# A change to a kernel

A Trainium2 kernel in raw Bass. Each change is traced through the code before it is run; then its result is given, and at the end why.

## The kernel

This version passes the check below. Parts that the changes do not touch are left out, as marked.

~~~python
from contextlib import ExitStack
import numpy as np
import concourse.bass as bass
from concourse import mybir
F32 = mybir.dt.float32
I32 = mybir.dt.int32
BF16 = mybir.dt.bfloat16
ALU = mybir.AluOpType
ACT = mybir.ActivationFunctionType
AX = mybir.AxisListType
P = 128
D = 128
G = 8
HALF = G // 2
SLOTS = 4
CHUNKS = 4
FIRST_CHUNK = 4
FAR = -1.0e38
# ... lines 19 to 24 stand in the diff
    return ap.to_broadcast(shape)
class Plan:
    def __init__(self, nc, ctx, x, src, edge_attr):
        self.N, self.E = x.shape[0], src.shape[0]
        tiles = -(-self.E // P)
        self.NG = -(-tiles // G)
        self.last_tiles = tiles - (self.NG - 1) * G
        self.TT = self.NG * G
        self.TB = -(-self.TT // P)
# ... lines 34 to 39 stand in the diff
            return ctx.enter_context(nc.sbuf_tensor(name, shape, dt))
        def dram(name, shape):
            return nc.dram_tensor(name, shape, F32, kind="Internal").ap()
        NB, TB, NP, TT = self.NB, self.TB, self.NP, self.TT
        self.banks = [ctx.enter_context(nc.psum_tensor(f"bank{b}", [P, 512], F32)) for b in range(8)]
        self.ident = sb("ident", [P, P])
        self.ident_b = sb("ident_b", [P, P], BF16)
        self.head8, self.head4 = sb("head8", [P, D]), sb("head4", [P, D])
# ... lines 48 to 61 left out
        self.whole_pen = sb("whole_pen", [P, TB * P])
        self.window_i = sb("window_i", [1, TB * P], I32)
        self.tile_last_i = sb("tile_last_i", [P, TB], I32)
# ... lines 65 to 70 stand in the diff
        self.row_tab = dram("row_tab", [2 * TB * P])
        self.gat_tab = dram("gat_tab", [NP, D + 16])
# ... lines 73 to 76 left out
        self.attr_tab = dram("attr_tab", [self.NG * P, G * P])
        self.part_tab = {H: dram(f"part_tab{H}", [TT * P, D + 2 * H]) for H in (8, 4)}
def wait(eng, sem, value):
    if isinstance(value, int) and value <= 0:
        return
    eng.wait_ge(sem, value)
def settle(eng, passed):
    eng.sem_inc(passed, 1)
class Stage:
# ... lines 86 to 90 left out
        self.left = shared["left"]
# ... lines 92 to 100 left out
    def indirect(self, name):
        return self.nc.alloc_semaphore(self.name(name))
# ... lines 103 to 110 left out
    def tensor(self, ctx, name, shape, dt=F32):
        return ctx.enter_context(self.nc.sbuf_tensor(self.name(name), shape, dt))
    def close(self):
        self.shared["left"] = list(self.used.values())
def chain(eng, sem):
    count = [0]
    def link(ins):
        count[0] += 1
        ins.then_inc(sem, 1)
        eng.wait_ge(sem, count[0])
    return link
def setup_graph(nc, pl, sems, x, src, dst, edge_weight, node_vec):
    sem = Stage(nc, sems)
    TB, NB = pl.TB, pl.NB
    E = pl.E
# ... lines 126 to 129 left out
    with ExitStack() as ctx:
        def sb(name, shape, dt=F32):
            return sem.tensor(ctx, name, shape, dt)
# ... lines 133 to 182 left out
        before = sb("before", [P, NB])
# ... lines 184 to 203 left out
        ps = pl.banks
        with nc.Block() as block:
# ... lines 206 to 253 left out
            def _(pool):
# ... lines 255 to 276 left out
                for half, (lo, hi) in enumerate(halves):
                    for b in range(lo, hi):
                        pool.indirect_dma_start(out=found[:, b, :], out_offset=None, in_=pl.dl_tab,
                                                in_offset=bass.IndirectOffsetOnAxis(ap=tb_i[:, b:b + 1], axis=0)
# ... lines 281 to 398 left out
            def _(pe):
                sem.clear_last(pe)
                def shift(bank, vals, n, done):
                    pe.matmul(ps[bank][:, 0:n], shift_m[:, :], vals[:, 0:n], start=True, stop=True)
                    pe.matmul(ps[bank][:, 64:64 + n - 1], corner_m[:, :], vals[:, 0:n - 1], start=True, stop=True
                              ).then_inc(done, 1)
                def prefix(bank, vals, n, done):
                    pe.matmul(ps[bank][:, 0:n], below_m[:, :], vals[:, 0:n], start=True, stop=True)
                    pe.matmul(ps[bank][:, 64:64 + n], ones_m[:, :], vals[:, 0:n], start=True, stop=True
                              ).then_inc(done, 1)
# ... lines 409 to 423 left out
                pe.transpose(ps[3][0:2 * TB, 0:P], tile_rows[:, :], pl.ident[:, :]).then_inc(rows_turned, 1)
                pe.wait_ge(dl_ready, 1)
                for n, tiles in enumerate((src_f, dl[:, :, P:2 * P], last_in_tile, weight)):
                    for half in range(2):
                        wait(pe, turned_used, 2 * n + half - 1)
# ... lines 429 to 438 left out
def edge_sweep(nc, pl, sems, kind, H, tab, q_tab, part_tab, last_rows, scale, w):
    sem = Stage(nc, sems)
    TW = tab.shape[1]
    QW = q_tab.shape[1]
    C = D // H
    R = G * H
    W = D + 2 * H
    NG = pl.NG
# ... lines 447 to 449 left out
    S = SLOTS
    act_builds = kind in ("tconv", "gatv2")
    with ExitStack() as ctx:
        def sb(name, shape, dt=F32):
            return sem.tensor(ctx, name, shape, dt)
# ... lines 455 to 474 left out
        if kind in ("gat", "tconv"):
            attr_t = [sb(f"attr_t{u}", [P, G * P]) for u in range(2 if kind == "gat" else S)]
# ... lines 477 to 483 left out
        small = pl.banks[5]
        alpha_t = small[0:R, 0:P]
# ... lines 486 to 492 stand in the diff
        neg_loaded = [sem(f"neg_loaded{u}") for u in range(S)]
        part_stored = [sem(f"part_stored{u}") for u in range(S)]
# ... lines 495 to 511 left out
        step = sem("score_step")
        STEPS = {"gat": 6, "gatv2": 4}.get(kind, 0)
        if kind in ("gat", "tconv"):
            attr_loaded = [sem(f"attr_loaded{u}") for u in range(S)]
# ... lines 516 to 525 left out
        ring = [(i, i // S, i % S) for i in range(NG + 3)]
        FIRST, LAST = 2 * S, (NG - 3) // S * S
        def bodies(eng, body):
            for i, k, u in ring[:NG + 3]:
                body(i, k, u, i)
        def near(i, k, u, n, d):
            return i + d, k + (u + d) // S, (u + d) % S, n + d
        def tiles_of(n):
# ... lines 534 to 539 stand in the diff
                window = [sp.alloc_register(sem.name(f"window{t}")) for t in range(G)]
                def load(i, k, u, n):
                    if n >= S:
                        wait(sp, q_done, (i - S + 1) * QB)
                    sp.load(window, pl.window_i[0:1, bass.ds(i * G, G)])
                    for t in range(G):
                        first = sp.snap(window[t], min_val=0, max_val=pl.NP)
                        sp.dma_start(qwin[u][:, t, :], q_tab[bass.ds(first, P), :]).then_inc(q_loaded[u], 16)
                    if n >= S:
                        wait(sp, max_done, i - S + 1)
                    marks = pl.neg_tab[bass.ds(i * G, G), :].unsqueeze(1)
                    sp.dma_start(neg[u][:, :], bc(marks, [G, H, 2 * P])).then_inc(neg_loaded[u], 16)
                    if kind == "tconv":
                        sp.dma_start(attr_t[u][:, :], pl.attr_tab[bass.ds(i * P, P), :]).then_inc(attr_loaded[u], 16)
                def load_messages(i, k, u, n):
                    if n >= S:
                        wait(sp, attr_turned, 2 * (i - S + 1))
# ... lines 557 to 567 left out
                    if pl.E > base + full * P:
                        sp.dma_start(attr[u][0:pl.E - base - full * P, full, 64:D],
                                     pl.edge_attr[base + full * P:pl.E, :]).then_inc(attr_loaded[u], 16)
                def store_parts(i, k, u, n):
                    wait(sp, part_copied, (i + 1) * NPAIR)
                    out = part_tab[bass.ds(i * (G * P), G * P), :].rearrange("(t p) w -> p t w", p=P)
                    sp.dma_start(out, part[u][:, :, :]).then_inc(part_stored[u], 16)
                def store_attr(i, k, u, n):
                    wait(sp, attr_copied, 2 * (i + 1))
                    sp.dma_start(pl.attr_tab[bass.ds(i * P, P), :], attr_t[u % 2][:, :]).then_inc(attr_stored[u % 2], 16)
                def body(*g):
# ... lines 579 to 582 left out
                        load_messages(*g)
                    if kind == "gat" and has(n, -3):
# ... lines 585 to 596 stand in the diff
            @block.gpsimd
            def _(pool):
                def gather(i, k, u, n):
                    if n >= S:
                        wait(pool, msg_done, 3 * (i - S + 1))
                    settle(pool, pool_passed)
                    for t in range(tiles_of(n)):
                        pool.indirect_dma_start(out=rows[u][:, t, :], out_offset=None, in_=tab,
                                                in_offset=bass.IndirectOffsetOnAxis(
                                                    ap=pl.src_col[:, i * G + t:i * G + t + 1], axis=0)
                                                ).then_inc(gathered[u], 16)
# ... lines 608 to 619 stand in the diff
                    wait(act, hot_turned, i + 1)
                    act.activation(hot_t[:, :, :], hot_ps[:, 0:G * P].rearrange("p (t e) -> p t e", t=G), ACT.Copy
                                   ).then_inc(hot_copied, 1)
                def cast_hot(i, k, u, n):
                    wait(act, hot_built, i + 1)
                    if n >= S:
                        wait(act, part_done, NPAIR * (i - S + 1))
                    act.activation(hot[u][:, :, :], hot_b[u % 2][:, :, :], ACT.Copy).then_inc(hot_cast, 1)
                def measure(i, k, u, n, half):
# ... lines 629 to 642 left out
                def exps(i, k, u, n):
# ... lines 644 to 646 left out
                    act.activation(prob[:, :], diff[:, :], ACT.Exp, scale=scale).then_inc(exp_done, 1)
                def copy_parts(i, k, u, n, c):
                    if n >= S and c == 0:
                        wait(act, part_stored[u], 16 * k)
# ... lines 651 to 657 left out
                def cosines(i, k, u, n):
                    wait(act, folded, i + 1)
                    if n >= S:
                        wait(act, attr_turned, 2 * (i - S + 1))
# ... lines 662 to 669 left out
                def body(*g):
# ... lines 671 to 692 left out
                    if kind == "gat" and u % 2 == 0:
                        for d in (-2, -1):
                            if has(n, d):
                                folds(*near(*g, d))
# ... lines 697 to 702 stand in the diff
                            measure(i, 0, i, i, half)
                        build_hot(i, 0, i, i)
# ... lines 705 to 708 left out
            def _(pe):
# ... lines 710 to 717 left out
                def spread(i, k, u, n, h):
# ... lines 719 to 731 left out
                                      attr_t[u][:, t * P:(t + 1) * P], w["We"][:, :], start=True, stop=True)
                    for t in range(h * per, (h + 1) * per):
# ... lines 734 to 742 stand in the diff
                    wait(pe, alpha_done, QB * (i + 1))
                    if n >= 1:
                        wait(pe, msg_done, 3 * i)
                    settle(pe, pe_passed)
                    pe.transpose(alpha_t, alpha[:, :, :].rearrange("p t h -> p (t h)"), pl.ident[:, :]
# ... lines 748 to 797 left out
            def _(v):
# ... lines 799 to 805 left out
                def maxima(i, k, u, n):
# ... lines 807 to 817 left out
                    v.tensor_tensor(diff[:, :], alpha_t, seg_max[:, :], ALU.subtract).then_inc(diff_done, 1)
                def stepper(i, done=0):
                    at = [done]
                    def then(ins):
                        at[0] += 1
                        ins.then_inc(step, 1)
                        wait(v, step, i * STEPS + at[0])
# ... lines 825 to 834 left out
                def scores(i, k, u, n, h):
# ... lines 836 to 843 left out
                    if kind == "tconv":
                        e = e_ps[h][:, :].rearrange("p (t d) -> p t d", t=HALF)
                        kv = rows[u][:, t0:t1, :].rearrange("p t (a d) -> p t a d", a=2)
                        v.tensor_tensor(kv, kv, bc(e.unsqueeze(2), [P, HALF, 2, D]), ALU.add).then_inc(e_used, 1)
# ... lines 848 to 860 left out
                def angles(i, k, u, n):
# ... lines 862 to 866 left out
                    then(v.tensor_tensor(rel[:, :], rows[u][:, :, D + H], pl.weight_col[:, bass.ds(i * G, G)], ALU.subtract))
                    then(v.tensor_tensor(ang[:, :, :], bc(rel[:, :].unsqueeze(2), [P, G, 64]),
                                         bc(Wt_ps.unsqueeze(1), [P, G, 64]), ALU.mult))
                    then(v.tensor_tensor(a3, ang[:, :, :], bc(bt_ps.unsqueeze(1), [P, G, 64]), ALU.add))
                    then(v.tensor_scalar(tn, a, float(1 / (2 * np.pi)), MAGIC, ALU.mult, ALU.add))
                    then(v.tensor_scalar(tn, tn, MAGIC, None, ALU.subtract))
                    then(v.scalar_tensor_tensor(a, tn, -TWO_PI_HIGH, a, ALU.mult, ALU.add))
                    if n >= S:
# ... lines 875 to 880 stand in the diff
                    if n >= 2:
                        wait(v, part_done, NPAIR * (i - 1))
                    vals = rows[u][:, :, TW - D:TW] if kind in ("tconv", "mha") else rows[u][:, :, 0:D]
                    p = prob_ps.rearrange("p (t h) -> p t h", h=H)
                    v.tensor_copy(out[:, :, D:D + H], p).then_inc(msg_done, 1)
# ... lines 886 to 891 stand in the diff
                def body(*g):
                    n = g[3]
                    if has(n, -1):
                        maxima(*near(*g, -1))
                    if kind == "gat":
                        if has(n):
                            angles(*g)
                        if n == NG - 1:
                            v.wait_ge(attr_turned, 2 * (NG - S))
                            v.memset(attr[(NG - 1) % S][:, :, 64:D], 0.0).then_inc(tail_zeroed, 1)
# ... lines 902 to 926 left out
                bodies(v, body)
        sem.close()
# ... lines 929 to 947 stand in the diff
        C = D // H
        head = pl.head8 if H == 8 else pl.head4
        part_tab = pl.part_tab[H]
# ... lines 951 to 957 left out
    with ExitStack() as ctx:
        def sb(name, shape, dt=F32):
            return sem.tensor(ctx, name, shape, dt)
        if merge:
            num, den, top = sb("num", [P, NT]), sb("den", [H, NT]), sb("top", [H, NT])
# ... lines 963 to 974 stand in the diff
            first_rows = part_tab.rearrange("(t r) w -> t (r w)", r=P)
            full_tiles = pl.TT // P * P
            own_got = [sem.lasting(f"own_gathered{c}")[0] for c in range(len(chunks))]
            turned_tiles, copied = sem("turned_tiles"), sem("copied")
            args_ready, exps_ready, spread = sem("args_ready"), sem("exps_ready"), sem("spread")
# ... lines 980 to 986 stand in the diff
            W1, b1, W2 = ffn
            PARTS = W1.shape[1] // P
# ... lines 989 to 993 left out
            hidden_ps, ffn_ps = ps[4:6], ps[6:8]
# ... lines 995 to 1035 left out
        def rows_ready(eng, c):
            if gat:
                eng.wait_ge(terms_ready, c + 1)
            else:
                eng.wait_ge(written, chunks[c][1] * len(groups))
        with nc.Block() as block:
            @block.sync
            def _(sp):
# ... lines 1044 to 1068 left out
                    sp.dma_start(t[:, :], a if len(a.shape) == 2 else a.partition_broadcast(P)).then_inc(pieces_loaded, 16)
                if merge:
                    def move_firsts(cols, done, load):
# ... lines 1072 to 1080 stand in the diff
                    move_firsts(W, firsts_loaded, True)
                    sp.wait_ge(firsts_joined, 1)
                    move_firsts(D + H, firsts_stored, False)
                    sp.wait_ge(firsts_stored, 16 * first_dmas)
                n_stored = 0
                for c, (lo, hi) in enumerate(chunks):
# ... lines 1087 to 1107 left out
            def _(pool):
                if merge:
                    gather_last(pool, pl, part_tab, last_rows, last_got, done_blocks, TB)
                    pool.wait_ge(firsts_stored, 16 * first_dmas)
                    for c, (lo, hi) in enumerate(chunks):
                        for b in range(lo, hi):
                            pool.indirect_dma_start(out=own[:, b, :], out_offset=None, in_=part_tab,
                                                    in_offset=bass.IndirectOffsetOnAxis(ap=pl.part_i[:, b:b + 1], axis=0)
                                                    ).then_inc(own_got[c], 16)
                if proj:
                    for c, (lo, hi) in enumerate(chunks):
                        if gat:
                            rows_ready(pool, c)
                        for b in range(lo, hi):
                            if not gat:
                                pool.wait_ge(written, (b + 1) * len(groups))
                            pool.indirect_dma_start(out=q_tab, out_offset=bass.IndirectOffsetOnAxis(
                                ap=pl.compact_i[:, b:b + 1], axis=0), in_=q_rows[:, b, :], in_offset=None
# ... lines 1126 to 1128 left out
            def _(pe):
                sem.clear_last(pe)
                if after == "norm":
                    pe.wait_ge(loaded, 16 * n_loads)
# ... lines 1133 to 1139 stand in the diff
                                ins = pe.transpose(ps[bank + half][0:n_rows, (g - a) * P:(g - a + 1) * P],
# ... lines 1141 to 1147 stand in the diff
                                      stop=True).then_inc(spread, 1)
                    pe.wait_ge(carried, 2)
                    for half, (a, b) in enumerate(HALVES):
                        for g in range(a, b):
# ... lines 1152 to 1158 stand in the diff
                    ins.then_inc(back, 1)
                if proj:
# ... lines 1161 to 1163 left out
                    def turn(b):
                        pe.wait_ge(block_ready, b + 1)
                        wait(pe, turned_copied, b - 1)
                        pe.transpose(in_ps[b % 2][:, 0:P], x_in[:, b, :], pl.ident[:, :]).then_inc(turned, 1)
# ... lines 1168 to 1177 left out
                def ffn_turn(b):
                    wait(pe, ffn_copied, b - 1)
                    pe.transpose(ps[b % 2][:, 0:P], pl.hn[:, b, :], pl.ident[:, :]).then_inc(ffn_turned, 1)
# ... lines 1181 to 1215 left out
            def _(act):
                def tiles():
                    n = 0
                    for to, n_rows, bank in ((num, P, 0), (den, H, 2), (top, H, 4)):
                        for half, (a, b) in enumerate(HALVES):
                            n += 1
                            act.wait_ge(turned_tiles, n)
                            act.activation(to[:, a * P:b * P], ps[bank + half][0:n_rows, 0:(b - a) * P], ACT.Copy
                                           ).then_inc(copied, 1)
                    act.wait_ge(args_ready, 1)
                    act.activation(keep_e[:, :], keep[:, :], ACT.Exp, scale=scale).then_inc(exps_ready, 1)
                    act.activation(take_e[:, :], take[:, :], ACT.Exp, scale=scale).then_inc(exps_ready, 1)
                    act.wait_ge(join_args, 1)
                    act.activation(f_own[:, :, :], d_own[:, :, :], ACT.Exp, scale=scale).then_inc(join_exps, 1)
                    act.activation(f_run[:, :, :], d_run[:, :, :], ACT.Exp, scale=scale).then_inc(join_exps, 1)
# ... lines 1231 to 1236 left out
                def elus(c):
                    lo, hi = chunks[c]
                    act.wait_ge(elu_args, c + 1)
                    act.activation(below[:, 0:hi - lo, :], below[:, 0:hi - lo, :], ACT.Exp).then_inc(elu_exps, 1)
                def ffn_copy(b):
                    act.wait_ge(ffn_turned, b + 1)
                    wait(act, hidden_done, b - 1)
                    act.activation(ffn_t[b % 2][:, :], ps[b % 2][:, 0:P], ACT.Copy).then_inc(ffn_copied, 1)
# ... lines 1245 to 1281 left out
                if after == "ffn":
                    for step in range(len(chunks) + 2):
# ... lines 1284 to 1289 left out
                        if step >= 2:
                            inputs(step - 2)
# ... lines 1292 to 1297 left out
            @block.vector
            def _(v):
# ... lines 1300 to 1327 stand in the diff
                    v.wait_ge(join_exps, 2)
# ... lines 1329 to 1335 stand in the diff
                                             bc(f_run[:, a:b, :].unsqueeze(3), [P, b - a, H, C]), ALU.mult))
                    link(v.tensor_tensor(first[:, :, D:D + H], s_own[:, :, :], s_run[:, :, :], ALU.add))
                    v.tensor_tensor(first[:, :, 0:D], first[:, :, 0:D], carry[:, :, :], ALU.add).then_inc(firsts_joined, 1)
                def join(c):
                    lo, hi = chunks[c]
                    n, s = hi - lo, slice(lo, hi)
                    v.wait_ge(own_got[c], 16 * n * (merges + 1))
# ... lines 1343 to 1428 left out
                if after == "norm":
                    v.wait_ge(cols_loaded, 32)
                    v.tensor_copy(beta_wide[:, :], bc(beta_col[:, :], [P, P])).then_inc(beta_ready, 1)
# ... lines 1432 to 1442 left out
                if after == "ffn":
                    v.wait_ge(vectors_loaded, 16 * len(vectors))
                    link(v.tensor_tensor(pl.x_sb[:, :, :], pl.x_sb[:, :, :], bc(rows[2][:, :].unsqueeze(1), [P, NB, D]), ALU.add))
                    for step in range(len(chunks) + 2):
                        if step < len(chunks):
                            join(step)
                            use(step).then_inc(ffn_ready, 1)
                        if 1 <= step <= len(chunks):
                            feed_forward(step - 1)
                            mean_and_spread(step - 1, pl.x_sb).then_inc(input_ready, 1)
# ... lines 1453 to 1470 left out
def gnn_kernel(nc, a, out):
    sems = {"sets": ([], []), "left": [], "lasting": {}, "stages": 0}
    with ExitStack() as ctx:
# ... lines 1474 to 1481 stand in the diff
        with ExitStack() as c:
            w = {k: tile(c, "gat_" + k, [P, 64]) for k in ("Wt", "bt")}
# ... lines 1484 to 1490 left out
        for n in "12":
            with ExitStack() as c:
                We = tile(c, "We" + n, [P, D])
                stage = dict(proj=conv(n), pieces=[(We, a["L1_gnn_We" + n])])
                if n == "1":
                    node_stage(nc, pl, sems, merge=parts, after="ffn", norm_input=True,
                               vectors=[a["L0_gnn_ln_gamma"], a["L0_gnn_ln_beta"], a["L0_gnn_b2"]],
                               ffn=(a["L0_gnn_W1"], a["L0_gnn_b1"], a["L0_gnn_W2"]), **stage)
                else:
                    node_stage(nc, pl, sems, merge=parts, after="hidden", **stage)
                parts = sweep("tconv", 4, pl.kv_tab, pl.q_tab, 32 ** -0.5, {"We": We})
        w = {k: a[f"L2_gnn_{k}"] for k in ("Wq", "bq", "Wk", "bk", "Wv", "bv", "Wr", "br")}
        node_stage(nc, pl, sems, merge=parts, after="stream", norm_input=True,
# ... lines 1504 to 1508 left out
        for n in "12":
            with ExitStack() as c:
# ... lines 1511 to 1513 left out
                if n == "1":
                    node_stage(nc, pl, sems, merge=parts, after="stream", norm_input=True, **stage)
                else:
                    node_stage(nc, pl, sems, merge=parts, after="norm", vectors=post("1"), **stage)
                parts = sweep("gatv2", 8, pl.xl_tab, pl.q_tab, 1.0, {"att": v})
        node_stage(nc, pl, sems, merge=parts, after="norm_stream", vectors=post("2"), out=out)
# ... lines 1520 to 1533 left out
~~~

## The check

Each version is built for the chip and then run in the instruction-level simulator with its race detector on. The run must end, and the outputs must be finite and agree with the reference within bounds. A version can fail by a data race, a semaphore race, a deadlock, NaN or inf, wrong values, a read of memory that it has not written, or a refusal by the build. The simulator fills memory that was never written with NaN and refuses most reads of bytes that still belong to an earlier tile.

## Change 1, to the kernel above

~~~diff
--- before.py
+++ after.py
@@ -19,6 +19,8 @@
 TINY = 1.0e-9
 EPS = 1.0e-5
 MAGIC = 12582912.0
+MERGE_LAG = 5
+MERGE_STEPS = 13
 TWO_PI_HIGH = 6.28125
 TWO_PI_LOW = float(2 * np.pi - 6.28125)
 def bc(ap, shape):
@@ -34,6 +36,10 @@
         self.NB = -(-self.N // P)
         self.NP = self.NB * P
         self.DL_W = 2 * P + 4
+        self.EARLY = 0
+        while (self.EARLY + 1) * (P // G) + MERGE_LAG + MERGE_STEPS <= self.NG + 3:
+            self.EARLY += 1
+        self.LATE = self.TB - self.EARLY
         self.edge_attr = edge_attr
         assert self.NG >= 16 and x.shape[1] == D
         def sb(name, shape, dt=F32):
@@ -65,6 +71,9 @@
         self.part_i = sb("part_i", [P, NB], I32)
         self.goes_on_pen = sb("goes_on_pen", [P, TB])
         self.has_edges = sb("has_edges", [P, NB])
+        self.num_run = sb("num_run", [P, 1 + P])
+        self.den_run = sb("den_run", [G, 1 + P])
+        self.top_run = sb("top_run", [G, 1 + P])
         self.compact_i = sb("compact_i", [P, NB], I32)
         self.dl_tab = dram("dl_tab", [TB * P, self.DL_W])
         self.neg_tab = dram("neg_tab", [TB * P, 2 * P])
@@ -486,7 +495,23 @@
         fwd = small[0:R, 3 * P:4 * P]
         prob_ps, max_ps = small[:, P:P + R], small[:, P + R:P + 2 * R]
         part_ps = [pl.banks[6], pl.banks[7]]
+        last = sb("last", [P, W])
+        first = sb("first", [P, W])
+        carry = sb("carry", [P, D])
+        num = sb("num", [P, P])
+        den = sb("den", [H, P])
+        keep, take = sb("keep", [H, P]), sb("take", [H, P])
+        den_in = sb("den_in", [P, H])
+        m_run, m_all = sb("m_run", [P, H]), sb("m_all", [P, H])
+        f_own, f_run = sb("f_own", [P, H]), sb("f_run", [P, H])
+        head = pl.head8 if H == 8 else pl.head4
+        turn_ps2 = small[:, 2 * P:3 * P]
         gathered = [sem.indirect(f"gathered{u}") for u in range(S)]
+        block_got = sem.indirect("block_got")
+        firsts_loaded, firsts_stored, firsts_joined = sem("firsts_loaded"), sem("firsts_stored"), sem("firsts_joined")
+        keep_args, keep_exps = sem("keep_args"), sem("keep_exps")
+        join_args, join_exps = sem("join_args"), sem("join_exps")
+        runs_ready, merge_step = sem("runs_ready"), sem("merge_step")
         last_got, passes = sem.lasting("last_gathered")
         done_blocks = (NG - 1) // (P // G)
         q_loaded = [sem(f"q_loaded{u}") for u in range(S)]
@@ -534,6 +559,12 @@
             return pl.last_tiles if n == NG - 1 else G
         def has(n, d=0):
             return 0 <= n + d < NG
+        def merging(n):
+            g, step = divmod(n - MERGE_LAG, P // G)
+            return (g - 1, step) if 1 <= g <= pl.EARLY and step < MERGE_STEPS else (0, -1)
+        def wait_parts(eng, end):
+            for u in range(S):
+                eng.wait_ge(part_stored[u], 16 * len(range(u, end * (P // G), S)))
         with nc.Block() as block:
             @block.sync
             def _(sp):
@@ -585,12 +616,22 @@
                         store_attr(*near(*g, -3))
                     if has(n, -2):
                         store_parts(*near(*g, -2))
+                    b, at = merging(n)
+                    rank0 = part_tab.rearrange("(t r) w -> t (r w)", r=P)[b * P:(b + 1) * P, :]
+                    if at == 0:
+                        wait_parts(sp, b + 1)
+                        wait(sp, firsts_stored, 16 * b)
+                        sp.dma_start(first[:, :], rank0[:, 0:W]).then_inc(firsts_loaded, 16)
+                    if at == MERGE_STEPS - 1:
+                        sp.wait_ge(firsts_joined, 2 * (b + 1))
+                        sp.dma_start(rank0[:, 0:D + H], first[:, 0:D + H]).then_inc(firsts_stored, 16)
                 load(0, 0, 0, 0)
                 load(1, 0, 1, 1)
                 bodies(sp, body)
                 for u in range(S):
                     count = len(range(u, NG, S))
                     sp.wait_ge(part_stored[u], 16 * count)
+                sp.wait_ge(firsts_stored, 16 * pl.EARLY)
                 if kind == "gat":
                     for u in range(2):
                         sp.wait_ge(attr_stored[u], 16 * len(range(u, NG, 2)))
@@ -608,12 +649,18 @@
                 def body(*g):
                     if has(g[3], 2):
                         gather(*near(*g, 2))
+                    b, at = merging(g[3])
+                    if at == 0:
+                        wait_parts(pool, b + 1)
+                        wait(pool, keep_args, b)
+                        pool.indirect_dma_start(out=last[:, :], out_offset=None, in_=part_tab[0:(b + 1) * P * P, :],
+                                                in_offset=bass.IndirectOffsetOnAxis(ap=pl.tile_last_i[:, b:b + 1], axis=0)
+                                                ).then_inc(block_got, 16)
                 gather(0, 0, 0, 0)
                 gather(1, 0, 1, 1)
                 bodies(pool, body)
-                for u in range(S):
-                    pool.wait_ge(part_stored[u], 16 * len(range(u, done_blocks * (P // G), S)))
-                gather_last(pool, pl, part_tab, last_rows, last_got, 0, done_blocks)
+                wait_parts(pool, done_blocks)
+                gather_last(pool, pl, part_tab, last_rows, last_got, pl.EARLY, done_blocks)
             @block.scalar
             def _(act):
                 def copy_hot(i, k, u, n):
@@ -697,6 +744,16 @@
                         for d in (-2, -1):
                             if has(n, d):
                                 cosines(*near(*g, d))
+                    merge(*merging(n - 2))
+                def merge(b, at):
+                    if at == 4:
+                        act.wait_ge(keep_args, b + 1)
+                        act.activation(keep[:, :], keep[:, :], ACT.Exp, scale=scale).then_inc(keep_exps, 1)
+                        act.activation(take[:, :], take[:, :], ACT.Exp, scale=scale).then_inc(keep_exps, 1)
+                    if at == 8:
+                        act.wait_ge(join_args, b + 1)
+                        act.activation(f_own[:, :], f_own[:, :], ACT.Exp, scale=scale).then_inc(join_exps, 1)
+                        act.activation(f_run[:, :], f_run[:, :], ACT.Exp, scale=scale).then_inc(join_exps, 1)
                 if act_builds:
                     for i in range(2):
                         for half in range(2):
@@ -734,9 +791,29 @@
                         ins = pe.matmul(q_ps[h][:, (t - h * per) * QW:(t - h * per + 1) * QW], hot_t[:, t, :],
                                         qwin[u][:, t, :], start=True, stop=True)
                     ins.then_inc(q_done, 1)
+                def merge(b, at):
+                    if at == 2:
+                        pe.wait_ge(block_got, 16 * (b + 1))
+                        pe.transpose(turn_ps2[:, :], last[:, 0:D], pl.ident[:, :])
+                    if at == 3:
+                        pe.transpose(turn_ps2[0:H, :], last[:, D:D + H], pl.ident[:, :])
+                    if at == 4:
+                        pe.transpose(turn_ps2[0:H, :], last[:, D + H:W], pl.ident[:, :])
+                    if at == 6:
+                        pe.wait_ge(keep_exps, 2 * (b + 1))
+                        pe.matmul(turn_ps2[:, :], head[0:H, :], take[:, :], start=True, stop=True)
+                    if at == 7:
+                        pe.matmul(turn_ps2[:, :], head[0:H, :], keep[:, :], start=True, stop=True)
+                    if at == 8:
+                        pe.wait_ge(runs_ready, 2 * (b + 1))
+                        pe.transpose(turn_ps2[:, 0:H], pl.den_run[0:H, 0:P], pl.ident[0:H, 0:H])
+                        pe.transpose(turn_ps2[:, H:2 * H], pl.top_run[0:H, 0:P], pl.ident[0:H, 0:H])
+                    if at == 10:
+                        pe.transpose(turn_ps2[:, :], pl.num_run[:, 0:P], pl.ident[:, :])
                 def turn_probs(i, k, u, n):
                     wait(pe, exp_done, i + 1)
                     settle(pe, pe_passed)
+                    merge(*merging(n))
                     pe.transpose(max_ps, seg_max[:, :], pl.ident[0:R, 0:R])
                     pe.transpose(prob_ps, prob[:, :], pl.ident[0:R, 0:R]).then_inc(prob_turned, 1)
                 def turn_alpha(i, k, u, n):
@@ -875,6 +952,57 @@
                         wait(v, cos_done, i - S + 1)
                     v.scalar_tensor_tensor(ang2[u][:, :, :].rearrange(fl), tn, -TWO_PI_LOW, a, ALU.mult, ALU.add
                                            ).then_inc(angle_done, 1)
+                def merge(b, at):
+                    pen = pl.whole_pen[0:H, b * P:(b + 1) * P]
+                    den_run, top_run = pl.den_run[0:H, :], pl.top_run[0:H, :]
+                    done = [16 * b + {2: 0, 3: 2, 4: 3, 6: 6, 8: 8, 10: 12}.get(at, 0)]
+                    def link(ins):
+                        done[0] += 1
+                        ins.then_inc(merge_step, 1)
+                        v.wait_ge(merge_step, done[0])
+                    if at == 2:
+                        for t, n_rows in ((pl.num_run, P), (pl.den_run, H), (pl.top_run, H)):
+                            if b == 0:
+                                ins = v.memset(t[0:n_rows, 0:1], 0.0)
+                            else:
+                                ins = v.tensor_copy(t[0:n_rows, 0:1], t[0:n_rows, P:P + 1])
+                        link(ins)
+                        link(v.tensor_copy(num[:, :], turn_ps2[:, :]))
+                    if at == 3:
+                        link(v.tensor_copy(den[:, :], turn_ps2[0:H, :]))
+                    if at == 4:
+                        top = turn_ps2[0:H, :]
+                        link(v.tensor_tensor_scan(top_run[:, 1:1 + P], pen, top, top_run[:, 0:1], ALU.add, ALU.max))
+                        link(v.tensor_tensor(keep[:, :], top_run[:, 0:P], pen, ALU.add))
+                        link(v.tensor_tensor(keep[:, :], keep[:, :], top_run[:, 1:1 + P], ALU.subtract))
+                        v.tensor_tensor(take[:, :], top, top_run[:, 1:1 + P], ALU.subtract).then_inc(keep_args, 1)
+                    if at == 6:
+                        v.wait_ge(keep_exps, 2 * (b + 1))
+                        link(v.tensor_tensor(num[:, :], turn_ps2[:, :], num[:, :], ALU.mult))
+                        link(v.tensor_tensor(den[:, :], den[:, :], take[:, :], ALU.mult))
+                        v.tensor_tensor_scan(den_run[:, 1:1 + P], keep[:, :], den[:, :], den_run[:, 0:1], ALU.mult, ALU.add
+                                             ).then_inc(runs_ready, 1)
+                    if at == 7:
+                        v.tensor_tensor_scan(pl.num_run[:, 1:1 + P], turn_ps2[:, :], num[:, :], pl.num_run[:, 0:1],
+                                             ALU.mult, ALU.add).then_inc(runs_ready, 1)
+                    if at == 8:
+                        v.wait_ge(firsts_loaded, 16 * (b + 1))
+                        link(v.tensor_tensor(m_run[:, :], turn_ps2[:, H:2 * H], bc(pl.goes_on_pen[:, b:b + 1], [P, H]), ALU.add))
+                        link(v.tensor_tensor(m_all[:, :], first[:, D + H:W], m_run[:, :], ALU.max))
+                        link(v.tensor_copy(den_in[:, :], turn_ps2[:, 0:H]))
+                        link(v.tensor_tensor(f_own[:, :], first[:, D + H:W], m_all[:, :], ALU.subtract))
+                        v.tensor_tensor(f_run[:, :], m_run[:, :], m_all[:, :], ALU.subtract).then_inc(join_args, 1)
+                    if at == 10:
+                        v.wait_ge(join_exps, 2 * (b + 1))
+                        x = first[:, 0:D].rearrange("p (h c) -> p h c", c=C)
+                        link(v.tensor_tensor(x, x, bc(f_own[:, :].unsqueeze(2), [P, H, C]), ALU.mult))
+                        link(v.tensor_tensor(den_in[:, :], den_in[:, :], f_run[:, :], ALU.mult))
+                        link(v.tensor_tensor(first[:, D:D + H], first[:, D:D + H], f_own[:, :], ALU.mult))
+                        link(v.tensor_tensor(carry[:, :].rearrange("p (h c) -> p h c", c=C),
+                                             turn_ps2[:, :].rearrange("p (h c) -> p h c", c=C),
+                                             bc(f_run[:, :].unsqueeze(2), [P, H, C]), ALU.mult))
+                        v.tensor_tensor(first[:, D:D + H], first[:, D:D + H], den_in[:, :], ALU.add).then_inc(firsts_joined, 1)
+                        v.tensor_tensor(first[:, 0:D], first[:, 0:D], carry[:, :], ALU.add).then_inc(firsts_joined, 1)
                 def messages(i, k, u, n):
                     out = msg[u % 2]
                     wait(v, prob_turned, i + 1)
@@ -886,6 +1014,7 @@
                     v.tensor_tensor(out[:, :, 0:D].rearrange("p t (h c) -> p t h c", c=C),
                                     vals.rearrange("p t (h c) -> p t h c", c=C),
                                     bc(p.unsqueeze(3), [P, G, H, C]), ALU.mult).then_inc(msg_done, 1)
+                    merge(*merging(n))
                     v.tensor_tensor(out[:, :, D + H:W], max_ps.rearrange("p (t h) -> p t h", h=H),
                                     bc(pl.last_col[:, bass.ds(i * G, G)].unsqueeze(2), [P, G, H]), ALU.mult
                                     ).then_inc(msg_done, 1)
@@ -929,19 +1058,21 @@
     return last_got, passes, done_blocks
 def gather_last(pool, pl, part_tab, last_rows, got, first, end):
     for g in range(first, end):
-        pool.indirect_dma_start(out=last_rows[:, g, :], out_offset=None, in_=part_tab[0:min(end * P, pl.TT) * P, :],
+        pool.indirect_dma_start(out=last_rows[:, g - pl.EARLY, :], out_offset=None, in_=part_tab[0:min(end * P, pl.TT) * P, :],
                                 in_offset=bass.IndirectOffsetOnAxis(ap=pl.tile_last_i[:, g:g + 1], axis=0)
                                 ).then_inc(got, 16)
 def node_stage(nc, pl, sems, merge=None, after=None, vectors=(), norm_input=False, proj=None, pieces=(), out=None,
                ffn=None):
     sem = Stage(nc, sems)
     TB, NB = pl.TB, pl.NB
-    NT = TB * P
+    E, L = pl.EARLY, pl.LATE
+    NT = L * P
     edges = [0] + [FIRST_CHUNK + -(-(NB - FIRST_CHUNK) * c // (CHUNKS - 1)) for c in range(CHUNKS)]
     chunks = list(zip(edges, edges[1:]))
     most = max(hi - lo for lo, hi in chunks)
     ps = pl.banks
-    HALVES = ((0, 4), (4, TB))
+    HALVES = ((0, min(4, L)),) if L <= 4 else ((0, 4), (4, L))
+    PARTS_IN = len(HALVES)
     if merge:
         H, scale, last_rows, (last_got, merges, done_blocks) = merge
         W = D + 2 * H
@@ -963,12 +1094,12 @@
             num_run, den_run, top_run = sb("num_run", [P, 1 + NT]), sb("den_run", [H, 1 + NT]), sb("top_run", [H, 1 + NT])
             keep, take = sb("keep", [H, NT]), sb("take", [H, NT])
             keep_e, take_e = sb("keep_e", [H, NT]), sb("take_e", [H, NT])
-            first = sb("first", [P, TB, W])
-            carry = sb("carry", [P, TB, D])
-            m_run, m_all = sb("m_run", [P, TB, H]), sb("m_all", [P, TB, H])
-            d_own, d_run = sb("d_own", [P, TB, H]), sb("d_run", [P, TB, H])
-            f_own, f_run = sb("f_own", [P, TB, H]), sb("f_run", [P, TB, H])
-            s_own, s_run = sb("s_own", [P, TB, H]), sb("s_run", [P, TB, H])
+            first = sb("first", [P, L, W])
+            carry = sb("carry", [P, L, D])
+            m_run, m_all = sb("m_run", [P, L, H]), sb("m_all", [P, L, H])
+            d_own, d_run = sb("d_own", [P, L, H]), sb("d_run", [P, L, H])
+            f_own, f_run = sb("f_own", [P, L, H]), sb("f_run", [P, L, H])
+            s_own, s_run = sb("s_own", [P, L, H]), sb("s_run", [P, L, H])
             own = sb("own", [P, NB, W])
             share, weight = sb("share", [P, NB, H]), sb("weight", [P, NB, H])
             att = pl.hn if after == "ffn" else own[:, :, 0:D]
@@ -980,7 +1111,7 @@
             carried, back = sem("carried"), sem("back")
             firsts_zeroed, firsts_loaded, firsts_joined = sem("firsts_zeroed"), sem("firsts_loaded"), sem("firsts_joined")
             firsts_stored, join_args, join_exps = sem("firsts_stored"), sem("join_args"), sem("join_exps")
-            first_dmas = (full_tiles > 0) + (pl.TT > full_tiles)
+            first_dmas = (full_tiles > E * P) + (pl.TT > full_tiles)
         stats, moments = sb("stats", [P, NB, 6]), sb("moments", [P, NB, 2])
         std, rstd, shift = sb("std", [P, NB]), sb("rstd", [P, NB]), sb("shift", [P, NB])
         if after == "ffn":
@@ -1072,9 +1203,10 @@
                         def move(tile, rows):
                             dst, src = (tile, rows) if load else (rows, tile)
                             sp.dma_start(dst, src).then_inc(done, 16)
-                        n = full_tiles // P
+                        n = full_tiles // P - E
                         if n:
-                            move(first[:, 0:n, 0:cols], first_rows[0:full_tiles, 0:cols].rearrange("(g p) w -> p g w", p=P))
+                            move(first[:, 0:n, 0:cols],
+                                 first_rows[E * P:full_tiles, 0:cols].rearrange("(g p) w -> p g w", p=P))
                         if pl.TT > full_tiles:
                             move(first[0:pl.TT - full_tiles, n, 0:cols], first_rows[full_tiles:pl.TT, 0:cols])
                     sp.wait_ge(firsts_zeroed, 1)
@@ -1133,7 +1265,7 @@
                     pe.wait_ge(beta_ready, 1)
                     pe.matmul(ps[7][:, 0:n_out * D], beta_wide[:, :], wcat[:, :], start=True, stop=True).then_inc(beta_done, 1)
                 if merge:
-                    pe.wait_ge(last_got, 16 * TB * (merges + 1))
+                    pe.wait_ge(last_got, 16 * L * (merges + 1))
                     for lo, hi, n_rows, bank in ((0, D, P, 0), (D, D + H, H, 2), (D + H, W, H, 4)):
                         for half, (a, b) in enumerate(HALVES):
                             for g in range(a, b):
@@ -1141,7 +1273,7 @@
                                                    last_rows[:, g, lo:hi], pl.ident[:, :])
                             ins.then_inc(turned_tiles, 1)
                     pe.wait_ge(exps_ready, 2)
-                    pe.wait_ge(copied, 6)
+                    pe.wait_ge(copied, 3 * PARTS_IN)
                     for f, bank in ((keep_e, 0), (take_e, 2)):
                         for half, (a, b) in enumerate(HALVES):
                             pe.matmul(ps[bank + half][:, 0:(b - a) * P], head[0:H, :], f[:, a * P:b * P], start=True,
@@ -1152,7 +1284,7 @@
                             ins = pe.transpose(ps[4 + half][:, (g - a) * P:(g - a + 1) * P], num_run[:, g * P:(g + 1) * P],
                                                pl.ident[:, :])
                         ins.then_inc(back, 1)
-                    for g in range(TB):
+                    for g in range(L):
                         pe.transpose(ps[6][:, 2 * g * H:(2 * g + 1) * H], den_run[:, g * P:(g + 1) * P], pl.ident[0:H, 0:H])
                         ins = pe.transpose(ps[6][:, (2 * g + 1) * H:(2 * g + 2) * H], top_run[:, g * P:(g + 1) * P],
                                            pl.ident[0:H, 0:H])
@@ -1300,28 +1432,32 @@
                 link = chain(v, dve)
                 def tiles():
                     v.memset(first[:, :, :], 0.0).then_inc(firsts_zeroed, 1)
-                    for t in (num_run, den_run, top_run):
-                        ins = v.memset(t[:, 0:1], 0.0)
+                    for t, left, n_rows in ((num_run, pl.num_run, P), (den_run, pl.den_run, H), (top_run, pl.top_run, H)):
+                        ins = v.tensor_copy(t[:, 0:1], left[0:n_rows, P:P + 1])
                     link(ins)
-                    v.wait_ge(copied, 6)
-                    link(v.tensor_tensor_scan(top_run[:, 1:1 + NT], pl.whole_pen[0:H, :], top[:, :], 0.0, ALU.add, ALU.max))
-                    link(v.tensor_tensor(keep[:, :], top_run[:, 0:NT], pl.whole_pen[0:H, :], ALU.add))
+                    pen = pl.whole_pen[0:H, E * P:TB * P]
+                    v.wait_ge(copied, 3 * PARTS_IN)
+                    link(v.tensor_tensor_scan(top_run[:, 1:1 + NT], pen, top[:, :], top_run[:, 0:1], ALU.add, ALU.max))
+                    link(v.tensor_tensor(keep[:, :], top_run[:, 0:NT], pen, ALU.add))
                     link(v.tensor_tensor(keep[:, :], keep[:, :], top_run[:, 1:1 + NT], ALU.subtract))
                     v.tensor_tensor(take[:, :], top[:, :], top_run[:, 1:1 + NT], ALU.subtract).then_inc(args_ready, 1)
                     v.wait_ge(exps_ready, 2)
                     link(v.tensor_tensor(den[:, :], den[:, :], take_e[:, :], ALU.mult))
-                    v.tensor_tensor_scan(den_run[:, 1:1 + NT], keep_e[:, :], den[:, :], 0.0, ALU.mult, ALU.add).then_inc(carried, 1)
-                    v.wait_ge(spread, 4)
+                    v.tensor_tensor_scan(den_run[:, 1:1 + NT], keep_e[:, :], den[:, :], den_run[:, 0:1], ALU.mult, ALU.add
+                                         ).then_inc(carried, 1)
+                    v.wait_ge(spread, 2 * PARTS_IN)
                     for half, (a, b) in enumerate(HALVES):
                         link(v.tensor_tensor(num[:, a * P:b * P], num[:, a * P:b * P], ps[2 + half][:, 0:(b - a) * P], ALU.mult))
-                    a = HALVES[0][1] * P
-                    link(v.tensor_tensor_scan(num_run[:, 1:1 + a], ps[0][:, 0:a], num[:, 0:a], 0.0, ALU.mult, ALU.add))
-                    v.tensor_tensor_scan(num_run[:, 1 + a:1 + NT], ps[1][:, 0:NT - a], num[:, a:NT], num_run[:, a:a + 1],
-                                         ALU.mult, ALU.add).then_inc(carried, 1)
-                    v.wait_ge(back, 3)
+                    for half, (a, b) in enumerate(HALVES):
+                        ins = v.tensor_tensor_scan(num_run[:, 1 + a * P:1 + b * P], ps[half][:, 0:(b - a) * P],
+                                                   num[:, a * P:b * P], num_run[:, a * P:a * P + 1], ALU.mult, ALU.add)
+                        if b < L:
+                            link(ins)
+                    ins.then_inc(carried, 1)
+                    v.wait_ge(back, PARTS_IN + 1)
                     v.wait_ge(firsts_loaded, 16 * first_dmas)
-                    into = ps[6][:, 0:2 * TB * H].rearrange("p (g k h) -> p g k h", k=2, h=H)
-                    link(v.tensor_tensor(m_run[:, :, :], into[:, :, 1, :], bc(pl.goes_on_pen[:, :].unsqueeze(2), [P, TB, H]), ALU.add))
+                    into = ps[6][:, 0:2 * L * H].rearrange("p (g k h) -> p g k h", k=2, h=H)
+                    link(v.tensor_tensor(m_run[:, :, :], into[:, :, 1, :], bc(pl.goes_on_pen[:, E:TB].unsqueeze(2), [P, L, H]), ALU.add))
                     link(v.tensor_tensor(m_all[:, :, :], first[:, :, D + H:W], m_run[:, :, :], ALU.max))
                     v.tensor_tensor(d_own[:, :, :], first[:, :, D + H:W], m_all[:, :, :], ALU.subtract)
                     v.tensor_tensor(d_run[:, :, :], m_run[:, :, :], m_all[:, :, :], ALU.subtract).then_inc(join_args, 1)
@@ -1329,7 +1465,7 @@
                     v.tensor_tensor(s_own[:, :, :], first[:, :, D:D + H], f_own[:, :, :], ALU.mult)
                     v.tensor_tensor(s_run[:, :, :], into[:, :, 0, :], f_run[:, :, :], ALU.mult)
                     x = first[:, :, 0:D].rearrange("p g (h c) -> p g h c", c=C)
-                    v.tensor_tensor(x, x, bc(f_own[:, :, :].unsqueeze(3), [P, TB, H, C]), ALU.mult)
+                    v.tensor_tensor(x, x, bc(f_own[:, :, :].unsqueeze(3), [P, L, H, C]), ALU.mult)
                     for half, (a, b) in enumerate(HALVES):
                         link(v.tensor_tensor(carry[:, a:b, :].rearrange("p g (h c) -> p g h c", c=C),
                                              ps[4 + half][:, 0:(b - a) * D].rearrange("p (g h c) -> p g h c", h=H, c=C),
@@ -1474,8 +1610,8 @@
         pl = Plan(nc, ctx, a["x"], a["src"], a["edge_attr_64"])
         def tile(c, name, shape):
             return c.enter_context(nc.sbuf_tensor(name, shape, F32))
-        last_flat = tile(ctx, "last_rows", [P, pl.TB * (D + 16)])
-        last_rows = {H: last_flat[:, 0:pl.TB * (D + 2 * H)].rearrange("p (g w) -> p g w", w=D + 2 * H) for H in (8, 4)}
+        last_flat = tile(ctx, "last_rows", [P, pl.LATE * (D + 16)])
+        last_rows = {H: last_flat[:, 0:pl.LATE * (D + 2 * H)].rearrange("p (g w) -> p g w", w=D + 2 * H) for H in (8, 4)}
         def sweep(kind, H, tab, q_tab, scale, w):
             return H, scale, last_rows[H], edge_sweep(nc, pl, sems, kind, H, tab, q_tab, pl.part_tab[H], last_rows[H], scale, w)
         setup_graph(nc, pl, sems, a["x"], a["src"], a["dst"], a["edge_weight"], a["node_vec"])
~~~

### Trace

1. The diff, hunk by hunk.
 - Constants `MERGE_LAG = 5` and `MERGE_STEPS = 13`.
 - `Plan` gains `EARLY` and `LATE`, plus SBUF `num_run`, `den_run` and `top_run`, each 129 columns wide.
 - `edge_sweep` gains SBUF temporaries, `turn_ps2` (bank 5, columns 256:384) and semaphores from `block_got` to `merge_step`.
 - `merging` and `wait_parts` are added.
 - SP loads and stores rank-0 rows of `part_tab` through `first`.
 - Pool gathers `last` per block, and the tail gather starts at `pl.EARLY`.
 - ACT, PE and Vector each gain a `merge`.
 - `gather_last` shifts its destination by EARLY.
 - `node_stage` shrinks from TB to L blocks and changes its `HALVES`, counts and scan seeds.
 - `last_flat` shrinks to LATE blocks.

2. Schedule. Block b has g=b+1, and step s falls at index 5+16(b+1)+s. Block 0 runs from 21 (s=0) to 33 (s=12), and block 1 from 37 to 49. The last block, EARLY-1, ends at 16·EARLY+17. The loop condition gives 16·EARLY+18 <= NG+3, so this index is at most NG+2, the last index of `ring[:NG + 3]`. SP and Pool therefore reach all their steps.

3. Do PE and Vector reach step 10? Their index is the n of `turn_probs` and `messages`, which has to be a real group. Step 10 is at 16·EARLY+15. With NG=16·EARLY+15 that index equals NG, and SP would wait on `firsts_joined` for ever. Any larger NG below the next block is safe. The old `HALVES = ((0, 4), (4, TB))` needs TB of at least 5, and the bank widths cap TB at 8, so NG is in 65..128 and only 79, 95, 111 and 127 are bad. The shape is not printed, so this stays a small risk. It also follows that EARLY is at least 3.

4. Link counts of Vector per block. Step 2 has two links (0 to 2), step 3 one (3), step 4 three (6), step 6 two (8), step 7 none, step 8 four (12), step 10 four (16). The start table {2:0,3:2,4:3,6:6,8:8,10:12} and `16 * b` agree with these.

5. Bank 5 sharing. PE writes `turn_ps2` in `turn_probs`, then its last transpose increments `prob_turned`. Vector waits for `prob_turned` at the head of `messages`. Vector's merge reads sit before the third `msg_done`, and the next `turn_alpha` has `wait(pe, msg_done, 3 * i)`. ACT does not read `turn_ps2` in the printed lines. Columns 0:128, 128:256 and 384:512 belong to `alpha_t`, `prob_ps` with `max_ps`, and `fwd`. The added columns are disjoint, and the bank handover is by semaphore. Where `Wt_ps` lies is left out.

6. Operands. The scan at step 4 has `pen` in SBUF and `top` in PSUM; at step 7 `turn_ps2` is PSUM and `num` SBUF. Step 8 reads PSUM plus an SBUF broadcast, and step 10 likewise. No instruction has two PSUM inputs, Pool touches no PSUM, and all the PSUM outputs that merge adds come from PE in fp32. These match the Trainium skill's PSUM page.

7. The exponent handshakes. Vector step 4 increments `keep_args`; ACT waits b+1, then makes two `keep_exps`; PE and Vector wait 2(b+1) at step 6. ACT does this at body index n+2, while step 6 belongs to group n+2, whose messages come after its own exps in a later body. No cycle appears. `join_args` and `join_exps` run the same way from 8 to 10. `runs_ready` is incremented at 6 and 7 and reaches 2(b+1) before PE step 8.

8. Reuse of `last` and `first`. Pool's `wait(pool, keep_args, b)` follows Vector step 4, which follows PE's third transpose of `last`. SP reloads `first` after `wait(sp, firsts_stored, 16 * b)`, and each store waits for both `firsts_joined` increments. Both tiles are safe.

9. Could `wait_parts` be met by a later store? For block 0 it wants 16·4 per slot. Store 16+u needs `part_copied`, and ACT's copy into that slot first waits `part_stored[u]` at 16k. Only one store per slot is in flight, so the value is unambiguous.

10. `node_stage`. Blocks gathered: done_blocks-EARLY in the sweep and TB-done_blocks after it, L in all, matching `16 * L * (merges + 1)`. (NG-1)//16 is at least EARLY. `turned_tiles` and `copied` reach 3·PARTS_IN, `spread` 2·PARTS_IN, `back` PARTS_IN+1. The seed `num_run[:, a * P:a * P + 1]` is the previous half's last element, and the first seed is column P of the plan's run tile, written because EARLY is at least 1. `first_rows[E * P:full_tiles]` has L or L-1 blocks. The arithmetic carries over.

11. DRAM `part_tab`. Who orders Pool's gather with SP's rank-0 store? Block 0's store is issued at SP index 33: `sp.dma_start(rank0[:, 0:D + H], ...).then_inc(firsts_stored, 16)`. Pool's gather of block 1 is at index 37 with `in_=part_tab[0:(b + 1) * P * P, :]`, rows 0 to 32767, which includes block 0's rank-0 rows. Pool waits parts below group 32, `keep_args` 1, and for `gather(39)` `msg_done` 3·36. None of these waits is on `firsts_stored`; the parts store of group 31 is issued before the rank-0 store, and `firsts_stored` is waited for only by SP. The skill's DMA page says completion semaphores alone order DMAs, and different queues give no order.

12. Are the same bytes really touched? `tile_last_i[:, 1]` should point inside block 1's tiles, so the fetched rows would be disjoint from block 0's. The overlap is in the source region the instruction names. That the passing code cuts this source at `min(end * P, pl.TT) * P` while later groups are still being stored suggests that the named region counts. Against that, scatters into the whole `q_tab` follow each other without waits, though all on one queue.

13. The tail repeats it. `gather_last(..., pl.EARLY, done_blocks)` names rows from 0, and Pool has only `wait_parts(pool, done_blocks)` before it. The rank-0 store of block EARLY-1 can still be in flight. In the node stage all is ordered, since SP ends the sweep with `sp.wait_ge(firsts_stored, 16 * pl.EARLY)`.

14. Weighing. Arithmetic, link counts and bank handovers hold. A race between the rank-0 store and the next block's gather needs the named region to be compared; if only fetched rows are compared it vanishes. The NG edge case is a smaller risk. The forecast is a narrow lean to a data race in DRAM `part_tab`, first between block 0's store and block 1's gather.

Verdict before the run: it fails with a data race (chance of passing: 45 in 100).

### Result

The version passed the check.

## Why change 1 passed

A near version deadlocked:

~~~text
DeadlockException: Deadlock detected!
simulate(): machine quiescent with 11 timeline(s) still parked — deadlock:
  Core 0: DVE waits for an instruction of its own.
  Core 0: DVE is stuck at I-19837 (TensorTensor, kernel.py:999): stage_semaphore_1_8 (Sem108) is 13 and must be >= 16. DVE I-19837 (TensorTensor, kernel.py:999) would add 1, but DVE is stuck at it; 466 more instructions would add to it.
  Core 0: PE is stuck at I-14790 (EventSemaphore, just before kernel.py:824): stage_semaphore_1_28 (Sem130) is 32 and must be >= 33. DVE I-19850 (TensorScalarPtr, kernel.py:911) would add 1, but comes 8 instructions after I-19837, where DVE is stuck; 1045 more instructions would add to it.
[cut]
~~~

From that version to this one:

~~~diff
--- before.py
+++ after.py
@@ -956,5 +956,5 @@
                     pen = pl.whole_pen[0:H, b * P:(b + 1) * P]
                     den_run, top_run = pl.den_run[0:H, :], pl.top_run[0:H, :]
-                    done = [19 * b + {2: 0, 3: 2, 4: 3, 6: 6, 7: 8, 8: 8, 10: 15}.get(at, 0)]
+                    done = [16 * b + {2: 0, 3: 2, 4: 3, 6: 6, 8: 8, 10: 12}.get(at, 0)]
                     def link(ins):
                         done[0] += 1
~~~

The easiest place to break is the hand-kept start value in Vector's `merge`. Each call builds a new `done`, while `merge_step` keeps counting, so the table must equal the linked instructions already run. `link` runs 2 times at step 2, 1 at step 3, 3 at step 4, 2 at step 6, none at step 7, 4 at step 8 and 4 at step 10: 16 per block. The line `done = [16 * b + {2: 0, 3: 2, 4: 3, 6: 6, 8: 8, 10: 12}.get(at, 0)]` has exactly these sums.

The near version had `19 * b` and `10: 15`. In block 0, after step 8 the semaphore stands at 12. The first link of step 10 adds 1, giving 13, but waits for 15 + 1 = 16. The message says this: Sem108 "is 13 and must be >= 16", with DVE waiting for an instruction of its own. PE then waits for an increment 8 instructions behind the stuck one.

The deciding rule comes from the code: `v.wait_ge(merge_step, done[0])` follows the increment on the same queue, so a value above the true count can never be reached. A value that is too low would end the wait early and lose the order between dependent Vector instructions (not run).

On a chip. No chip run of this version is shown, and a pass in the simulator leaves that open.

The trace in hindsight. Step 4 made the decisive recount correctly. Steps 11 to 14 went wrong. Step 11 found that in the sweep only SP waits for the `firsts_stored` that `sp.dma_start(rank0[:, 0:D + H], ...)` raises, which the printed waits bear out. It then let the declared source `part_tab[0:(b + 1) * P * P, :]` stand for the bytes read. Step 12 saw that `tile_last_i[:, b:b + 1]` should pick rows in block b's own tiles, while the earlier store touches rank-0 rows of block b-1, and still step 14 forecast a race. With disjoint rows there is no shared byte to order. The pass fits that; that the checker compares only fetched rows is likely, not shown. Step 12's reading of the `min(end * P, pl.TT) * P` cut as evidence was a guess. For the same block, SP waits for `firsts_joined`, which comes after `block_got`. The same holds for step 13's tail.

Step 3's edge, NG = 16·EARLY+15, would hang because PE and Vector never reach step 10 (not run); the passing run's shape evidently avoids it.

To carry over. When a helper restarts its semaphore count from a table, add up the linked instructions step by step and per block against that table. For an indirect gather beside a store, compare the rows that the index column selects before calling an overlap of the declared region a race.
